# A change to a kernel

A Trainium2 kernel in raw Bass. Each change is traced through the code before it is run; then its result is given, and at the end why.

## The inputs

From the reference program:

~~~python
kernel_name = 'mk_perceiver_d1_seqx_r2_7e8c6c'
~~~

The reference program's inputs, by name, type and shape:

~~~text
x: float32 [4, 128, 1024]
ctx_2048: float32 [4, 2048, 1024]
L0_xattn_Wq: float32 [1024, 1024]
L0_xattn_bq: float32 [1024]
L0_xattn_Wkv: float32 [1024, 2048]
L0_xattn_bkv: float32 [2048]
L0_xattn_Wp: float32 [1024, 1024]
L0_xattn_bp: float32 [1024]
L0_attn_Wq: float32 [1024, 1024]
L0_attn_bq: float32 [1024]
L0_attn_Wk: float32 [1024, 1024]
L0_attn_bk: float32 [1024]
L0_attn_Wv: float32 [1024, 1024]
L0_attn_bv: float32 [1024]
L0_attn_Wo: float32 [1024, 1024]
L0_attn_bo: float32 [1024]
L0_ffn_gate_up_packed: int32 [5632, 128]
L0_ffn_gate_up_scales: float16 [8, 5632]
L0_ffn_down_packed: int32 [1024, 352]
L0_ffn_down_scales: float16 [22, 1024]
~~~

## The kernel

This version passes the check below. Parts that the changes do not touch are left out, as marked.

~~~python
from contextlib import ExitStack
import numpy as np
import concourse.bass as bass
from concourse import mybir
ALU = mybir.AluOpType
ACT = mybir.ActivationFunctionType
AX = mybir.AxisListType
F32 = mybir.dt.float32
F16 = mybir.dt.float16
U16 = mybir.dt.uint16
I32 = mybir.dt.int32
P = 128
B, S, D = 4, 128, 1024
T = B * S // P
HEADS, HD = 16, 64
KD = D // P
HALF = 512
NKV = 4 * 2048
KVT = NKV // P
X_SCALE, W_SCALE, K_SCALE = 16.0, 256.0, 64.0
# ... lines 21 to 26 left out
NB = 3
# ... lines 28 to 30 left out
NCH_UP, NCH = H_TILES // 2, H_TILES // 2 + 2 * NB
# ... lines 32 to 39 left out
def flat_bcast(row, n):
    return row.rearrange("(a n) -> a n", a=1).to_broadcast((P, n))
class Chip:
# ... lines 43 to 46 left out
        self.turn_sems, self.turns = [self.sem(f"turn_{n}") for n in ("turned", "hi", "lo")], 0
        self.row_added, self.rows_added = self.sem("row_added"), 0
        self.norm_sems, self.norms = [self.sem(f"norm_{n}") for n in ("steps", "var", "root", "rows")], 0
    def sem(self, name):
        return self.all.enter_context(self.nc.semaphore(name))
    def sb(self, ctx, name, shape, dt):
        return ctx.enter_context(self.nc.sbuf_tensor(name, shape, dt))
    def ps(self, ctx, name, shape, dt):
        return ctx.enter_context(self.nc.psum_tensor(name, shape, dt))
# ... lines 56 to 60 left out
        def _(sp):
            sp.dma_start(ident32[:], ident_d).then_inc(loaded, 16)
            sp.dma_start(x[:], x_d).then_inc(x_loaded, 16)
        @block.vector
        def _(dve):
            dve.wait_ge(loaded, 16)
            nc.vector.tensor_copy(ident16[:], ident32[:]).then_inc(made, 1)
            dve.wait_ge(made, 1)
# ... lines 69 to 71 left out
        def _(sp):
            for n in range(2):
                panels.load(sp, n)
            for dst, src in pairs:
                sp.dma_start(dst, src).then_inc(chip.rows_loaded, 16)
            for dst, src, loaded in apart:
                sp.dma_start(dst, src).then_inc(loaded, 16)
# ... lines 79 to 96 left out
class Turner:
    STEPS = 3 * T + 5
    def __init__(self, chip, ctx, banks, src, block_of, xt_hi, xt_lo, ident32, normed=None, stats=None,
                 loaded=None):
        self.nc, self.banks, self.src, self.block_of = chip.nc, banks, src, block_of
        self.xt_hi, self.xt_lo, self.ident32, self.normed, self.loaded = xt_hi, xt_lo, ident32, normed, loaded
        self.turned, self.hi_ready, self.lo_ready = chip.turn_sems
        self.step, self.var_ready, self.root_ready, self.rows_ready = chip.norm_sems
        self.units = [(t, h) for t in range(T) for h in range(2)]
        self.first, self.norms = chip.turns * len(self.units), chip.norms
# ... lines 107 to 126 left out
    def part(self, t, h):
        return slice(None), slice(4 * h, 4 * h + 4), slice(t * P, (t + 1) * P)
# ... lines 129 to 138 left out
    def vector(self, dve):
# ... lines 140 to 158 left out
        for n, (t, h) in enumerate(self.units):
            dve.wait_ge(self.hi_ready, self.first + n + 1)
            part = self.part(t, h)
# ... lines 162 to 164 left out
class WeightPanels:
    def __init__(self, chip, ctx, tag, sources, to=None):
        self.nc, self.sources = chip.nc, sources
        self.loaded = [chip.sem(f"{tag}_loaded{j}") for j in range(2)]
        self.hi_ready, self.lo_ready = chip.sem(f"{tag}_hi"), chip.sem(f"{tag}_lo")
        self.summed, self.taken = chip.sem(f"{tag}_summed"), chip.sem(f"{tag}_taken")
        self.stage = [chip.sb(ctx, f"{tag}_stage{j}", [P, KD, HALF], F32) for j in range(2)]
# ... lines 172 to 175 left out
        self.parts = [to[n] if n in to else [r[:] for r in ring[n % 2]] for n in range(len(sources))]
        self.next_load = 0
    def load(self, sp, n):
        assert n == self.next_load
        self.next_load += 1
        if n >= 2:
            sp.wait_ge(self.lo_ready, n - 1)
        sp.dma_start(self.stage[n % 2][:], self.sources[n])\
            .then_inc(self.loaded[n % 2], 16)
    def high(self, act, n):
        act.wait_ge(self.loaded[n % 2], 16 * (n // 2 + 1))
        if n >= 2 and self.in_ring[n]:
            act.wait_ge(self.summed, T * (n - 1))
        self.nc.scalar.activation(self.parts[n][0], self.stage[n % 2][:], ACT.Copy, scale=W_SCALE)\
            .then_inc(self.hi_ready, 1)
    def low(self, dve, n):
        dve.wait_ge(self.hi_ready, n + 1)
        self.nc.vector.scalar_tensor_tensor(out=self.parts[n][1], in0=self.stage[n % 2][:], scalar=W_SCALE,
# ... lines 194 to 200 stand in the diff
        acc = [chip.ps(ctx, f"{tag}_acc{n}", [P, HALF], F32) for n in range(2 * T)]
        turner = Turner(chip, ctx, acc[T:], *rows)
        block = ctx.enter_context(nc.Block())
        @block.sync
        def _(sp):
            last = splits[-1] if splits else panels.next_load - 3
            while panels.next_load < min(len(panels.sources), last + 3):
                panels.load(sp, panels.next_load)
        @block.scalar
        def _(act):
# ... lines 211 to 216 stand in the diff
            for m in split_first:
                panels.low(dve, m)
            dve.wait_ge(chip.rows_loaded, 16 * chip.loads)
            if added is not None:
                dve.wait_ge(chip.row_added, chip.rows_added + 1)
            for n in range(count):
                for t in range(T):
                    dve.wait_ge(panels.summed, T * (first + n) + t + 1)
                    nc.vector.scalar_tensor_tensor(out=out(n, t), in0=acc[T * (n % 2) + t][:], scalar=UNSCALE,
                                                   in1=addend(n, t), op0=ALU.mult,
                                                   op1=ALU.add).then_inc(panels.taken, 1)
                    if stats is not None and n == count - 1 and t > 0:
                        dve.wait_ge(panels.taken, T * (first + n) + t)
# ... lines 230 to 235 stand in the diff
        @block.tensor
        def _(pe):
            turner.tensor(pe)
            for n in range(count):
                w_hi, w_lo = panels.parts[first + n]
                pe.wait_ge(panels.lo_ready, first + n + 1)
                for t in range(T):
                    if n == 0:
                        turner.wait_tile(pe, t)
                    if n >= 2:
                        pe.wait_ge(panels.taken, T * (first + n - 2) + t + 1)
                    for k in range(KD):
                        tok = slice(t * P, (t + 1) * P)
                        for q, (a, b) in enumerate(((turner.xt_hi, w_hi), (turner.xt_hi, w_lo), (turner.xt_lo, w_hi))):
                            last = nc.tensor.matmul(acc[T * (n % 2) + t][:], a[:, k, tok], b[:, k, :],
                                                    start=(k == 0 and q == 0), stop=(k == KD - 1 and q == 2))
                    last.then_inc(panels.summed, 1)
        @block.gpsimd
        def _(pool):
            if added is not None:
                rows_, row = added
                pool.wait_ge(chip.rows_loaded, 16 * chip.loads)
                nc.gpsimd.tensor_tensor(rows_[:], rows_[:], row.unsqueeze(1).to_broadcast((P, T, D)),
                                        ALU.add).then_inc(chip.row_added, 1)
            if beside is not None:
                beside(pool)
# ... lines 262 to 269 left out
        self.amax, self.scale, self.inv = (chip.sb(ctx, f"qq_{n}", [P, T, HEADS], F32) for n in ("amax", "scale", "inv"))
# ... lines 271 to 302 left out
def keys_and_values(chip, ctx_d, rows, rows_loaded, w_hi, w_lo, bias, kt_d, v_d, vmax, ident16, queries, q_t, heads):
# ... lines 304 to 306 left out
    with ExitStack() as ctx:
        xt_hi = [chip.sb(ctx, f"kv_xthi{s}", [P, KD, P], F16) for s in range(2)]
        xt_lo = [chip.sb(ctx, f"kv_xtlo{s}", [P, KD, P], F16) for s in range(2)]
        key = [chip.sb(ctx, f"kv_key{s}", [P, D], F32) for s in range(2)]
        amax, scale, inv, scale64 = (chip.sb(ctx, f"kv_{n}", [P, HEADS], F32) for n in ("amax", "scale", "inv", "sc64"))
        parts = [chip.sb(ctx, f"kv_parts{s}", [P, HEADS, 2, HD], F16) for s in range(2)]
# ... lines 313 to 318 left out
        hi_ready, lo_ready = chip.sem("kv_xt_hi"), chip.sem("kv_xt_lo")
        summed, taken = chip.sem("kv_summed"), chip.sem("kv_taken")
# ... lines 321 to 326 left out
        block = ctx.enter_context(nc.Block())
        LAST_PAIR = KVT // 2 - 1
        STEPS = 6
# ... lines 330 to 380 left out
        def _(pe):
            def turn_queries(n):
                t, g = n // 2, n % 2
                pe.wait_ge(queries.step, 1 + 4 * T)
                if n >= 4:
                    pe.wait_ge(q_t_ready, n - 3)
                for h in range(8):
                    last = nc.tensor.transpose(q_bank[n % 4][:, h, :],
                                               queries.twice[:, t, 8 * g + h, :, :].rearrange("p c d -> p (c d)"),
                                               ident16[:])
                last.then_inc(q_turned, 1)
            def products(u, s, c):
                for k in range(KD):
                    for q, (a, b) in enumerate(((xt_hi, w_hi), (xt_hi, w_lo), (xt_lo, w_hi))):
                        last = nc.tensor.matmul(acc[c][:], a[s][:, k, :], b[:, c, k, :],
                                                start=(k == 0 and q == 0), stop=(k == KD - 1 and q == 2))
                last.then_inc(summed, 1)
            def body(i, first, last):
                for s in range(2):
                    u = 2 * i + s
                    pe.wait_ge(lo_ready, u + 1)
                    if last:
                        for n in range(T * s, T * s + T):
                            turn_queries(n)
                    for c in range(NC):
                        if not (first and s == 0):
                            pe.wait_ge(taken, NC * (u - 1) + c + 1)
                        products(u, s, c)
            each_pair(pe, body)
# ... lines 410 to 506 left out
        def _(pool):
            queries.gpsimd(pool)
# ... lines 509 to 519 left out
        at = slice(NKV * 3 // 4, tiles * P)
# ... lines 521 to 532 left out
def attend_quantised(chip, q_t, exp_scale, heads, v_scale, col, twice, o, ident32, ident16, x_d, x, stores):
    nc = chip.nc
    SLOTS = 2 * T
    SC = 1024
# ... lines 537 to 542 left out
    ORDER = (2, 3, 6, 7, 4, 0, 1, 5)
# ... lines 544 to 549 left out
    v_step, filled, copied = chip.sem("at_v_steps"), chip.sem("at_filled"), chip.sem("at_copied")
    bias_ready, bias_step, exp_done = chip.sem("at_bias_ready"), chip.sem("at_bias_steps"), chip.sem("at_exp")
    dma_turned = [chip.sem(f"at_dma_turned{j}") for j in range(2)]
    turned, out_v, out_s = chip.sem("at_turned"), chip.sem("at_out_vector"), chip.sem("at_out_scalar")
    summed, dma_summed = chip.sem("at_summed"), chip.sem("at_dma_summed")
# ... lines 555 to 557 left out
    with ExitStack() as ctx:
        magic = chip.sb(ctx, "at_magic", [P, 1], F32)
        v_room = twice[:].rearrange("p t h c d -> p (t h c d)").rearrange("p (j k d) -> p j k d", j=2, d=HD)
# ... lines 561 to 567 left out
        neg_max = [chip.sb(ctx, f"at_nmax{j}", [P, 1], F32) for j in range(2)]
        bias = [chip.sb(ctx, f"at_bias{j}", [P, 1], F32) for j in range(2)]
        part_sum = [chip.sb(ctx, f"at_psum{j}", [P, T, 2], F32) for j in range(2)]
        total = [chip.sb(ctx, f"at_total{j}", [P, T], F32) for j in range(2)]
        inv = [chip.sb(ctx, f"at_inv{j}", [P, T], F32) for j in range(2)]
# ... lines 573 to 579 left out
        score = [chip.ps(ctx, f"at_score{j}", [P, SC], F32) for j in range(2)]
        turn_banks = chip.ps(ctx, "at_turn", [P, 2, GB, P], F16)
        outp_banks = chip.ps(ctx, "at_outp", [P, 2, HALF], F32)
        turn = [turn_banks[:, j] for j in range(2)]
        outp = [outp_banks[:, j, 0:T * HD].rearrange("p (t d) -> p t d", d=HD) for j in range(2)]
        spread = [turn_banks[:].rearrange("p j b n -> p (j b n)").bitcast(F32), outp_banks[:].rearrange("p j n -> p (j n)")]
        block = ctx.enter_context(nc.Block())
# ... lines 587 to 794 left out
            def turned_out(g):
                dve.wait_ge(turned, TURNED0 + 4 * g + 2)
                dve.wait_ge(summed, SUMMED0 + 4 * (g - 1) + 2)
                nc.vector.tensor_copy(probt[1][:].bitcast(U16), turn[BANK[1]][:].bitcast(U16)).then_inc(out_v, 1)
# ... lines 799 to 855 left out
        def _(act):
# ... lines 857 to 863 left out
            def exps(i, g, n, e):
# ... lines 865 to 869 left out
                nc.scalar.activation(prob[n % 2][e], sc[n % 2][:, e * EC:(e + 1) * EC], ACT.Exp, bias=bias[n % 2][:],
                                     scale=qs_pair[j][:, t:t + 1], accum_out=part_sum[j][:, t, e:e + 1])\
                    .then_inc(exp_done, 1)
            def turned_out(g, k):
                act.wait_ge(turned, TURNED0 + 4 * g + k + 1)
                act.wait_ge(summed, SUMMED0 + 4 * (g - 1) + k + 1)
                nc.scalar.activation(probt[k][:].bitcast(U16), turn[BANK[k]][:].bitcast(U16), ACT.Copy).then_inc(out_s, 1)
# ... lines 877 to 889 left out
def rotate(nc, pool, y, step, n, cos, sin, swapped):
    for t in range(T):
        rows = heads_of(y[:, t, :])
        pairs, out = (a.rearrange("p r (i e) -> p r i e", e=2) for a in (rows, swapped[:, t]))
        table = sin.rearrange("p (i e) -> p i e", e=2)
        for e in range(2):
            nc.gpsimd.tensor_tensor(out[:, :, :, e], pairs[:, :, :, 1 - e],
                                    table[:, :, e].unsqueeze(1).to_broadcast((P, HEADS, HD // 2)),
                                    ALU.mult).then_inc(step, 1)
    pool.wait_ge(step, n + 2 * T)
    for t in range(T):
        rows = heads_of(y[:, t, :])
        nc.gpsimd.tensor_tensor(rows, rows, cos.unsqueeze(1).to_broadcast((P, HEADS, HD)),
                                ALU.mult).then_inc(step, 1)
    pool.wait_ge(step, n + 3 * T)
    for t in range(T):
        rows = heads_of(y[:, t, :])
# ... lines 907 to 1039 stand in the diff
                    act.wait_ge(inv_ready, g - 1)
                for j in range(HG):
                    nc.scalar.activation(s[g % 2][:, j, :], s[g % 2][:, j, :], ACT.Exp, bias=neg_max[g % 2][:, j:j + 1],
                                         accum_out=total[g % 2][:, j:j + 1]).then_inc(exps_done, 1)
            def turned_out(g):
# ... lines 1045 to 1058 stand in the diff
    return (ALU.logical_shift_left, bits) if bits >= 0 else (ALU.logical_shift_right, -bits)
class FeedLoads:
    LOADS = [(0, 1), (1, 4), (4, 8), (8, 12), (12, 16), (16, NCH)]
    def __init__(self, chip, words, scale, words_d, scales_d):
        self.words, self.scale, self.words_d, self.scales_d = words, scale, words_d, scales_d
# ... lines 1064 to 1066 left out
        return next(n for n, (lo, hi) in enumerate(self.LOADS) if lo <= c < hi)
    def words_of(self, c):
        return self.words[:, (c // 4) % 2, c % 4, :]
    def load(self, sp, n):
        lo, hi = self.LOADS[n]
        sp.dma_start(self.words[:, (lo // 4) % 2, lo % 4:lo % 4 + hi - lo, :], self.words_d[:, lo:hi, :])\
            .then_inc(self.words_loaded[n], 16)
    def load_scales(self, sp):
        for k in range(GROUPS):
            sp.dma_start(self.scale[k * GROUP_ROWS:(k + 1) * GROUP_ROWS, :, :].rearrange("p c n -> p (c n)"),
                         self.scales_d[k].rearrange("c n -> (c n)").rearrange("(a n) -> a n", a=1)
                         .to_broadcast((GROUP_ROWS, NSC * HALF))).then_inc(self.raw_loaded, 16)
class Weights:
    STEPS = 11
    def __init__(self, chip, tag, scale, mag, sign, coarse, fine, hi, lo):
        self.nc, self.scale, self.mag, self.sign = chip.nc, scale, mag, sign
        self.coarse, self.fine, self.hi, self.lo = coarse, fine, hi, lo
        self.step, self.ready = chip.sem(f"{tag}_steps"), chip.sem(f"{tag}_ready")
    def scales_of(self, c):
        half, b = divmod(c - NCH_UP, NB)
        first = c if c < NCH_UP else NCH_UP + half * (NB - 1 + SLOTS_LAST) + b
# ... lines 1088 to 1092 left out
    def make(self, dve, c, words, freed, count):
        nc, at = self.nc, self.STEPS * c
        first, slots = self.scales_of(c)
        scale = self.scale[:, first:first + slots, :]
# ... lines 1097 to 1115 left out
        for part, dst in ((coarse, self.hi[c % 2]), (fine, self.lo[c % 2])):
            if self.short(c):
                four = [v.rearrange("p (k e) n -> p k e n", e=2) for v in (dst, codes)]
                nc.vector.tensor_tensor(four[0][:, 0:2], four[1][:, 0:2],
                                        part[:, 0:3:2, :].unsqueeze(1).to_broadcast((P, 2, 2, HALF)),
                                        ALU.mult).then_inc(self.ready, 1)
                nc.vector.tensor_tensor(four[0][:, 2:4, 0, :], four[1][:, 2:4, 0, :],
                                        part[:, 1:2, :].to_broadcast((P, 2, HALF)), ALU.mult).then_inc(self.ready, 1)
# ... lines 1124 to 1128 left out
def project_and_feed_forward(chip, panels, first, feed, room, o, x, row, ident32, out_d):
    nc = chip.nc
    QC = 2
    COLS = QC * P
    BLOCK = WORD // QC
    down = [(half, b) for half in range(2) for b in range(NB)]
    LOADS = feed.LOADS
    UP_OUT = 1.0 / (X_SCALE * SC_SCALE * NIB_SCALE)
    DOWN_OUT = 1.0 / (H_SCALE * SC_SCALE * NIB_SCALE)
# ... lines 1138 to 1143 stand in the diff
            return both[:, 0], both[:, 1]
        pair0, pair1 = halves_of(panels.stage[0][:]), halves_of(panels.stage[1][:])
        o_hi, o_lo = pair0
        (w_hi0, w_lo0), (w_hi1, w_lo1) = panels.parts[first], panels.parts[first + 1]
        h_hi, h_lo = (pair1[0], w_hi0, w_lo0), (pair1[1], w_hi1, w_lo1)
        xt_hi = chip.sb(ctx, "f_xthi", [P, KD, T * P], F16)
        xt_lo = chip.sb(ctx, "f_xtlo", [P, KD, T * P], F16)
# ... lines 1151 to 1153 left out
        stats = chip.sb(ctx, "ff_stats", [P, T, 2, nc.vector.BN_STATS_DIM], F32)
        aggr = chip.sb(ctx, "ff_aggr", [P, T, nc.vector.BN_AGGR_DIM], F32)
        ln_small = chip.sb(ctx, "ff_ln_small", [P, 4, T], F32)
        scale = feed.scale
# ... lines 1158 to 1163 left out
        o_turned, o_hi_ready, o_lo_ready = (chip.sem(f"wo_{n}") for n in ("turned", "hi", "lo"))
        wo_summed, wo_taken, row_added = chip.sem("wo_summed"), chip.sem("wo_taken"), chip.sem("wo_row_added")
        stat_step, aggr_step, var_ready = chip.sem("ln_stats"), chip.sem("ln_aggr"), chip.sem("ln_var")
        ln_root_ready, ln_step, rows_ready = chip.sem("ln_root"), chip.sem("ln_steps"), chip.sem("ln_rows")
        x_turned, x_hi_ready, x_lo_ready = (chip.sem(f"ff_x_{n}") for n in ("turned", "hi", "lo"))
        scaled = chip.sem("ff_scaled")
        summed, sig_ready, hid_step = chip.sem("ff_summed"), chip.sem("ff_sig"), chip.sem("ff_hid_steps")
        hid_ready, h_hi_ready, h_lo_ready = chip.sem("ff_hid"), chip.sem("ff_h_hi"), chip.sem("ff_h_lo")
        taken, squared, mean_ready = chip.sem("ff_y"), chip.sem("ff_squared"), chip.sem("ff_mean")
        root_ready, norm_step = chip.sem("ff_root"), chip.sem("ff_norm_steps")
        out_ready, stored = chip.sem("ff_out"), chip.sem("ff_stored")
        block = ctx.enter_context(nc.Block())
        def blocks(n):
            return dn_acc[n % 4][:].rearrange("p (k n) -> p k n", n=P)
        def part(t, h):
            return slice(None), slice(4 * h, 4 * h + 4), slice(t * P, (t + 1) * P)
        @block.sync
        def _(sp):
            for n in range(3, len(LOADS)):
                sp.wait_ge(weights.ready, weights.made(LOADS[n][0] - 4))
                feed.load(sp, n)
            for t in range(T):
                sp.wait_ge(out_ready, t + 1)
                sp.dma_start(out_d[t], y[:, t, :]).then_inc(stored, 16)
            sp.wait_ge(stored, 16 * T)
        @block.tensor
        def _(pe):
            def turn_o(n):
                t, h = units[n]
                if n >= 4:
                    pe.wait_ge(o_lo_ready, n - 3)
                for k in range(4):
# ... lines 1196 to 1204 stand in the diff
                    for q, (a, b) in enumerate(((o_hi, w_hi), (o_hi, w_lo), (o_lo, w_hi))):
                        last = nc.tensor.matmul(acc[t % 2][n][:], a[:, k, tok], b[:, k, :],
                                                start=(k == 0 and q == 0), stop=(k == KD - 1 and q == 2))
                last.then_inc(wo_summed, 1)
            def turn_x(n):
# ... lines 1210 to 1214 left out
                else:
                    pe.wait_ge(x_lo_ready, n - 3)
                for k in range(4):
                    last = nc.tensor.transpose(dn_acc[n % 4][:, k * P:(k + 1) * P], by_nibble(o, t, 4 * h + k), ident32[:])
# ... lines 1219 to 1229 stand in the diff
            turn_x(2 * T - 1)
            pe.wait_ge(x_lo_ready, 2 * T)
            pe.wait_ge(wo_taken, 2 * T)
            for c in range(NCH_UP):
                weights.wait(pe, c)
                w_hi, w_lo = weights.hi[c % 2], weights.lo[c % 2]
                for j in range(QC):
                    if c:
                        pe.wait_ge(hid_ready, QC * (c - 1) + j + 1)
                    for g in range(2):
                        cols = slice(g * COLS + j * P, g * COLS + (j + 1) * P)
# ... lines 1241 to 1244 left out
                    last.then_inc(summed, 1)
# ... lines 1246 to 1260 left out
        def _(dve):
# ... lines 1262 to 1275 left out
            def hidden(c, j):
# ... lines 1277 to 1282 left out
                nc.vector.scalar_tensor_tensor(out=hid[j][:], in0=acc[j][1][:], scalar=UP_OUT * H_SCALE,
                                               in1=sig[j][:], op0=ALU.mult, op1=ALU.mult).then_inc(hid_ready, 1)
            def take(half, t):
                dve.wait_ge(summed, UP_SUMMED + T * (NB * half + NB - 1) + t + 1)
                nc.vector.tensor_scalar(y[:, t, half * HALF:(half + 1) * HALF], halves[half][t][:], DOWN_OUT, None,
                                        ALU.mult).then_inc(taken, 1)
            def finish(t):
                dve.wait_ge(squared, t + 1)
                total, var, root, tmp, rstd = (small[:, k, t:t + 1] for k in range(5))
                nc.vector.tensor_scalar(var, total, 1.0 / D, RMS_EPS, ALU.mult, ALU.add).then_inc(mean_ready, 1)
                dve.wait_ge(mean_ready, t + 1)
                rsqrt_steps(nc, dve, norm_step, 5 * t, root_ready, t + 1, var, root, tmp, rstd)
                nc.vector.scalar_tensor_tensor(out=y[:, t, :], in0=y[:, t, :], scalar=rstd, in1=x[:, t, :],
                                               op0=ALU.mult, op1=ALU.add).then_inc(out_ready, 1)
            def low_o(n):
                dve.wait_ge(o_hi_ready, n + 1)
                at = part(*units[n])
                nc.vector.scalar_tensor_tensor(out=o_lo[at], in0=blocks(n), scalar=X_SCALE, in1=o_hi[at],
# ... lines 1301 to 1312 stand in the diff
                var, root, tmp, rstd = (ln_small[:, k, t:t + 1] for k in range(4))
                dve.wait_ge(aggr_step, t + 1)
                nc.vector.tensor_scalar(var, aggr[:, t, 1:2], LN_EPS, None, ALU.add).then_inc(var_ready, 1)
                dve.wait_ge(var_ready, t + 1)
                rsqrt_steps(nc, dve, ln_step, 5 * t, ln_root_ready, t + 1, var, root, tmp, rstd)
                dve.wait_ge(o_turned, 2 * T)
                nc.vector.tensor_scalar(o[:, t, :], x[:, t, :], aggr[:, t, 0:1], rstd, ALU.subtract, ALU.mult)\
                    .then_inc(rows_ready, 1)
            def low_x(n):
                dve.wait_ge(x_hi_ready, n + 1)
                at = part(*units[n])
                nc.vector.scalar_tensor_tensor(out=xt_lo[at], in0=blocks(n), scalar=X_SCALE, in1=xt_hi[at],
# ... lines 1325 to 1337 stand in the diff
            low_x(2 * T - 1)
            make(1)
            for c in range(NCH_UP):
# ... lines 1341 to 1354 left out
        def _(act):
            def hidden(c, j):
                act.wait_ge(summed, QC * c + j + 1)
                if c:
                    act.wait_ge(hid_ready, QC * (c - 1) + j + 1)
                nc.scalar.activation(sig[j][:], acc[j][0][:], ACT.Sigmoid, scale=UP_OUT).then_inc(sig_ready, 1)
# ... lines 1361 to 1363 left out
            def high_o(n):
                act.wait_ge(o_turned, n + 1)
                nc.scalar.activation(o_hi[part(*units[n])], blocks(n), ACT.Copy, scale=X_SCALE).then_inc(o_hi_ready, 1)
            def root(t):
                act.wait_ge(var_ready, t + 1)
                nc.scalar.activation(ln_small[:, 1, t:t + 1], ln_small[:, 0, t:t + 1], ACT.Sqrt).then_inc(ln_root_ready, 1)
            def high_x(n):
                act.wait_ge(x_turned, n + 1)
# ... lines 1372 to 1377 stand in the diff
            for t in range(T):
                root(t)
                if t:
# ... lines 1381 to 1387 left out
            for t in range(T):
                act.wait_ge(taken, T + t + 1)
# ... lines 1390 to 1395 left out
        def _(pool):
            pool.wait_ge(feed.row_loaded, 16)
            nc.gpsimd.tensor_tensor(x[:], x[:], row.unsqueeze(1).to_broadcast((P, T, D)), ALU.add).then_inc(row_added, 1)
            for c in range(NCH_UP):
                for j in range(QC):
                    b, k = divmod(QC * c + j, WORD)
                    pool.wait_ge(h_hi_ready, QC * c + j + 1)
                    nc.gpsimd.tensor_tensor(h_lo[b][:, k, :], hid[j][:], h_hi[b][:, k, :], ALU.subtract).then_inc(h_lo_ready, 1)
# ... lines 1404 to 1407 left out
def build(nc, a, out_d):
    chip = Chip(nc)
# ... lines 1410 to 1414 left out
    def cols(n):
        return slice(n * HALF, (n + 1) * HALF)
    with chip.all, ExitStack() as whole:
        ident32 = chip.sb(whole, "ident32", [P, P], F32)
        ident16 = chip.sb(whole, "ident16", [P, P], F16)
# ... lines 1420 to 1423 left out
        with ExitStack() as cross:
            q_t = chip.sb(cross, "q_t", [P, HEADS, T * P], F16)
# ... lines 1426 to 1431 left out
            with ExitStack() as c:
# ... lines 1433 to 1435 left out
                rows = [chip.sb(c, f"kv_rows{s}", [P, KD, P], F32) for s in range(2)]
                ctx_loaded = [chip.sem(f"kv_rows_loaded{s}") for s in range(2)]
                q = o
                with ExitStack() as cc:
# ... lines 1440 to 1443 left out
                    bias = chip.sb(cc, "q_bias", [P, D], F32)
                    xt_hi, xt_lo = q_t[:, 0:KD, :], q_t[:, KD:2 * KD, :]
# ... lines 1446 to 1455 left out
        stats = row_stats_of(chip, whole)
        with ExitStack() as c:
            bias = chip.sb(c, "bias", [P, 4, D], F32)
            tables = chip.sb(c, "rope_tables", [P, 2, HD], F32)
            mask = chip.sb(c, "mask", [P, P], F32)
            panels = WeightPanels(chip, c, "wt", [h for w in ("wp", "wq2", "wk2", "wv2", "wo") for h in halves(a[w])])
            WORDS_AT = 8 * D + NSC * HALF // 2
            space = chip.sb(c, "space", [P, WORDS_AT + 4 * D], F32)
            def rows_at(n):
                return space[:, n:n + T * D].rearrange("p (t n) -> p t n", n=D)
            def part_at(at, shape, dt, **sizes):
                return space[:, at:at + shape[0]].bitcast(dt).rearrange(shape[1], **sizes)
# ... lines 1468 to 1474 stand in the diff
                    **{name: bias[:, 1 + n, 0:SLOTS_LAST * HALF // 2].bitcast(F16).rearrange("p (m n) -> p m n", n=HALF)
                       for n, name in enumerate(("coarse", "fine"))}}
            feed = FeedLoads(chip, part_at(WORDS_AT, (4 * D, "p (j k n) -> p j k n"), I32, j=2, n=HALF),
# ... lines 1478 to 1483 stand in the diff
                        (tables[:], a["rope"].rearrange("c p d -> p c d")), (mask[:], a["mask"]))
            project(chip, "pp", panels, 0, 2, (0, 1), ((2,), ()), (o, natural, xt_hi, xt_lo, ident32),
                    lambda n, t: x[:, t, cols(n)], lambda n, t: x[:, t, cols(n)], added=(x, bias[:, 0, :]),
                    stats=(stats, x))
            with ExitStack() as cc:
                swapped = chip.sb(cc, "rope_swapped", [P, T, HEADS, HD], F32)
                rope_step = chip.sem("rope_steps")
                def rotate_both(pool):
                    steps = 0
# ... lines 1493 to 1503 stand in the diff
           L0_ffn_gate_up_packed, L0_ffn_gate_up_scales, L0_ffn_down_packed, L0_ffn_down_scales):
    import concourse.bacc as bacc
    from concourse.bass_utils import run_bass_kernel_spmd
    pos = np.arange(S, dtype=np.float32)[:, None]
# ... lines 1508 to 1511 left out
    mask = np.where(np.triu(np.ones((S, S), bool), k=1), np.float32(-1e30), np.float32(0.0)).astype(np.float32)
    tiles, lanes = np.arange(H_TILES)[:, None], np.arange(P)[None, :]
    full = WORD * (tiles // WORD * P + lanes) + tiles % WORD
    last = INNER - LAST * P + (tiles - (NB - 1) * WORD) // 2 * (2 * P) + 2 * lanes + tiles % 2
# ... lines 1516 to 1557 left out
~~~

## The check

Each version is built for the chip and then run in the instruction-level simulator with its race detector on. The run must end, and the outputs must be finite and agree with the reference within bounds. A version can fail by a data race, a semaphore race, a deadlock, NaN or inf, wrong values, a read of memory that it has not written, or a refusal by the build. The simulator fills memory that was never written with NaN and refuses most reads of bytes that still belong to an earlier tile. The race detector takes semaphore waits and drains, with what follows from them, as order. Queue order serves between TensorE's matmuls and transposes, except in the row-tile case below; on another engine it does not order a compute instruction's write after an earlier compute instruction's read, whatever the distance. It also counts as data races, when nothing orders them, two engines on one PSUM bank and 32-partition quadrant, reads included; two matmuls from different row tiles of one tiling mode into one bank and quadrant; and two Pool instructions in which different Q7 cores both read or both write the same 16 partitions, the cores being counted from each operand's start partition. A wait on an engine's compute instruction covers its earlier compute instructions. Most reads of SBUF or PSUM bytes last written under another tensor's name are refused, padding included.

## Change 1, to the kernel above

~~~diff
--- before.py
+++ after.py
@@ -194,7 +194,7 @@
                                             in1=self.parts[n][0], op0=ALU.mult,
                                             op1=ALU.subtract).then_inc(self.lo_ready, 1)
 def project(chip, tag, panels, first, count, split_first, split_after, rows, addend, out, added=None, beside=None,
-            stats=None):
+            stats=None, after=None):
     nc = chip.nc
     splits = list(split_first) + [m for n in range(count) for m in split_after[n]]
     with ExitStack() as ctx:
@@ -211,6 +211,8 @@
             turner.scalar(act)
             for m in splits:
                 panels.high(act, m)
+            if after is not None:
+                after[1](act)
         @block.vector
         def _(dve):
             turner.vector(dve)
@@ -230,6 +232,8 @@
                         row_stats(nc, chip.norm_sems[0], *stats, t - 1)
                 for m in split_after[n]:
                     panels.low(dve, m)
+                if after is not None and n == after[0]:
+                    after[2](dve)
             dve.wait_ge(panels.taken, T * (first + count))
             if stats is not None:
                 row_stats(nc, chip.norm_sems[0], *stats, T - 1)
@@ -907,133 +911,156 @@
         nc.gpsimd.tensor_tensor(rows, rows, swapped[:, t], ALU.add).then_inc(step, 1)
     pool.wait_ge(step, n + 4 * T)
     return n + 4 * T
-def attend_causal(chip, y_q, y_k, y_v, mask, o, ident32, q_t, panels, split, feed, row):
+def attend_causal(chip, y_q, y_k, y_v, mask, o, ident32, ident16, q_parts, v_parts, spare, feed, row):
     nc = chip.nc
-    turned, q_out, k_out = chip.sem("ca_turned"), chip.sem("ca_q_out"), chip.sem("ca_k_out")
-    scored, masked, maxed = chip.sem("ca_scored"), chip.sem("ca_masked"), chip.sem("ca_maxed")
-    exps_done, p_turned, p_out = chip.sem("ca_exp"), chip.sem("ca_p_turned"), chip.sem("ca_p_out")
+    y_turned, hi_ready, lo_ready = (chip.sem(f"ca_{n}") for n in ("turned", "hi", "lo"))
+    v_step, v_split, p_hi_ready, p_split = (chip.sem(f"ca_{n}") for n in ("v_steps", "v_split", "p_hi", "p_split"))
+    scored, masked = chip.sem("ca_scored"), chip.sem("ca_masked")
+    max_found, maxed = chip.sem("ca_max_found"), chip.sem("ca_maxed")
+    exps_done, p_turned = chip.sem("ca_exp"), chip.sem("ca_p_turned")
+    p_out = [chip.sem("ca_p_out_scalar"), chip.sem("ca_p_out_vector")]
     summed, inv_ready, o_ready = chip.sem("ca_summed"), chip.sem("ca_inv"), chip.sem("ca_o")
     HG = 4
+    PART, LN_PROB = X_SCALE, float(np.log(1024.0))
     groups = [(t, c) for t in range(T) for c in range(HEADS // HG)]
     G = len(groups)
+    units = [(t, h, q) for t in range(T) for h in range(2) for q in range(2)]
     def head_of(c, j):
         return 2 * HG * (c // 2) + 2 * j + c % 2
     with ExitStack() as ctx:
-        k_t = chip.sb(ctx, "ca_kt", [P, KD, T * P], F32)
-        s = [chip.sb(ctx, f"ca_s{j}", [P, HG, P], F32) for j in range(2)]
-        p_t = [chip.sb(ctx, f"ca_pt{j}", [P, HG, P], F32) for j in range(2)]
+        k_parts = [chip.sb(ctx, f"ca_k{n}", [P, KD, T * P], F16) for n in ("hi", "lo")]
+        parts = (q_parts, k_parts)
+        rooms = [spare[:, n, :].rearrange("p (j h n) -> p j h n", j=2, n=P) for n in range(3)]
+        s = [rooms[0][:, j] for j in range(2)]
+        p_parts = [rooms[1][:, j].bitcast(F16).rearrange("p h (e n) -> p (h e) n", e=2) for j in range(2)]
+        p_t = [rooms[2][:, j].bitcast(F16).rearrange("p h (e n) -> p (h e) n", e=2) for j in range(2)]
         neg_max = [chip.sb(ctx, f"ca_nm{j}", [P, HG], F32) for j in range(2)]
         total = [chip.sb(ctx, f"ca_tot{j}", [P, HG], F32) for j in range(2)]
         inv = [chip.sb(ctx, f"ca_inv{j}", [P, HG], F32) for j in range(2)]
-        with ExitStack() as tctx:
-            bq = [chip.ps(tctx, f"ca_bq{n}", [P, 4, P], F32) for n in range(2)]
-            bk = [chip.ps(tctx, f"ca_bk{n}", [P, 4, P], F32) for n in range(2)]
-            block = tctx.enter_context(nc.Block())
-            units = [(t, h) for t in range(T) for h in range(2)]
-            @block.tensor
-            def _(pe):
-                for n, (t, h) in enumerate(units):
-                    if n >= 2:
-                        pe.wait_ge(q_out, n - 1)
-                        pe.wait_ge(k_out, n - 1)
-                    for y, bank in ((y_q, bq), (y_k, bk)):
-                        for k in range(4):
-                            at = (4 * h + k) * P
-                            last = nc.tensor.transpose(bank[n % 2][:, k, :], y[:, t, at:at + P], ident32[:])
-                    last.then_inc(turned, 1)
-            @block.scalar
-            def _(act):
-                for n, (t, h) in enumerate(units):
-                    act.wait_ge(turned, n + 1)
-                    nc.scalar.activation(q_t[:, 4 * h:4 * h + 4, t * P:(t + 1) * P], bq[n % 2][:], ACT.Copy)\
-                        .then_inc(q_out, 1)
-            @block.vector
-            def _(dve):
-                for n, (t, h) in enumerate(units):
-                    dve.wait_ge(turned, n + 1)
-                    nc.vector.tensor_copy(k_t[:, 4 * h:4 * h + 4, t * P:(t + 1) * P], bk[n % 2][:])\
-                        .then_inc(k_out, 1)
-                dve.wait_ge(k_out, len(units))
+        y_bank = [chip.ps(ctx, f"ca_y{n}", [P, 4, P], F32) for n in range(2)]
         score = [chip.ps(ctx, f"ca_score{n}", [P, HG, P], F32) for n in range(2)]
-        turn = [chip.ps(ctx, f"ca_turn{n}", [P, HG, P], F32) for n in range(2)]
+        turn = [chip.ps(ctx, f"ca_turn{n}", [P, 2 * HG, P], F16) for n in range(2)]
         outp = [chip.ps(ctx, f"ca_outp{n}", [P, HG, P], F32) for n in range(2)]
         block = ctx.enter_context(nc.Block())
+        def part(n, e):
+            t, h, q = units[n]
+            return parts[q][e][:, 4 * h:4 * h + 4, t * P:(t + 1) * P]
         @block.sync
         def _(sp):
             sp.dma_start(*row).then_inc(feed.row_loaded, 16)
+            sp.wait_ge(y_turned, len(units))
             feed.load(sp, 0)
             feed.load_scales(sp)
             feed.load(sp, 1)
             feed.load(sp, 2)
         @block.tensor
         def _(pe):
+            def turn_rows(n):
+                t, h, q = units[n]
+                if n >= 2:
+                    pe.wait_ge(lo_ready, n - 1)
+                for k in range(4):
+                    at = (4 * h + k) * P
+                    last = nc.tensor.transpose(y_bank[n % 2][:, k, :], (y_q, y_k)[q][:, t, at:at + P], ident32[:])
+                last.then_inc(y_turned, 1)
             def scores(g):
                 t, c = groups[g]
+                pe.wait_ge(lo_ready, 4 * t + 2 * (c // 2) + 2)
                 if g >= 2:
                     pe.wait_ge(masked, g - 1)
+                rows, tok = slice(HD * (c % 2), HD * (c % 2) + HD), slice(t * P, (t + 1) * P)
                 for j in range(HG):
-                    h = head_of(c, j)
-                    rows, tok = slice(HD * (h % 2), HD * (h % 2) + HD), slice(t * P, (t + 1) * P)
-                    last = nc.tensor.matmul(score[g % 2][:, j, :], q_t[rows, h // 2, tok], k_t[rows, h // 2, tok],
-                                            start=True, stop=True)
+                    at = head_of(c, j) // 2
+                    for n, (a, b) in enumerate(((0, 0), (0, 1), (1, 0))):
+                        last = nc.tensor.matmul(score[g % 2][:, j, :], q_parts[a][rows, at, tok], k_parts[b][rows, at, tok],
+                                                start=(n == 0), stop=(n == 2))
                 last.then_inc(scored, 1)
             def turns(g):
-                pe.wait_ge(exps_done, HG * (g + 1))
+                pe.wait_ge(p_split, g + 1)
                 if g >= 2:
-                    pe.wait_ge(p_out, g - 1)
-                for j in range(HG):
-                    last = nc.tensor.transpose(turn[g % 2][:, j, :], s[g % 2][:, j, :], ident32[:])
+                    pe.wait_ge(p_out[g % 2], g // 2)
+                for n in range(2 * HG):
+                    last = nc.tensor.transpose(turn[g % 2][:, n, :], p_parts[g % 2][:, n, :], ident16[:])
                 last.then_inc(p_turned, 1)
             def sums(g):
                 t, c = groups[g]
-                pe.wait_ge(p_out, g + 1)
+                if c >= 2:
+                    pe.wait_ge(v_split, t + 1)
+                pe.wait_ge(p_out[g % 2], g // 2 + 1)
                 if g >= 2:
                     pe.wait_ge(o_ready, g - 1)
                 for j in range(HG):
-                    h = head_of(c, j)
-                    last = nc.tensor.matmul(outp[g % 2][:, j, 0:HD], p_t[g % 2][:, j, :], y_v[:, t, h * HD:(h + 1) * HD],
-                                            start=True, stop=True)
+                    at = slice(head_of(c, j) * HD, (head_of(c, j) + 1) * HD)
+                    for n, (a, b) in enumerate(((0, 0), (0, 1), (1, 0))):
+                        last = nc.tensor.matmul(outp[g % 2][:, j, 0:HD], p_t[g % 2][:, a * HG + j, :], v_parts[b][:, t, at],
+                                                start=(n == 0), stop=(n == 2))
                 last.then_inc(summed, 1)
+            for n in range(3):
+                turn_rows(n)
             scores(0)
+            turn_rows(3)
             for g in range(G):
                 if g + 1 < G:
                     scores(g + 1)
+                if g + 4 < len(units):
+                    turn_rows(g + 4)
                 turns(g)
                 if g >= 1:
                     sums(g - 1)
             sums(G - 1)
         @block.vector
         def _(dve):
+            def low_rows(n):
+                dve.wait_ge(hi_ready, n + 1)
+                nc.vector.scalar_tensor_tensor(out=part(n, 1), in0=y_bank[n % 2][:], scalar=PART, in1=part(n, 0),
+                                               op0=ALU.mult, op1=ALU.subtract).then_inc(lo_ready, 1)
             def masks(g):
                 dve.wait_ge(scored, g + 1)
                 if g >= 2:
-                    dve.wait_ge(p_turned, g - 1)
-                nc.vector.scalar_tensor_tensor(out=s[g % 2][:], in0=score[g % 2][:], scalar=HD ** -0.5,
+                    dve.wait_ge(p_split, g - 1)
+                nc.vector.scalar_tensor_tensor(out=s[g % 2], in0=score[g % 2][:], scalar=HD ** -0.5 / (PART * PART),
                                                in1=mask[:].unsqueeze(1).to_broadcast((P, HG, P)), op0=ALU.mult,
                                                op1=ALU.add).then_inc(masked, 1)
                 dve.wait_ge(masked, g + 1)
-                nc.vector.tensor_reduce(neg_max[g % 2][:], s[g % 2][:], AX.X, ALU.max, negate=True).then_inc(maxed, 1)
+                nc.vector.tensor_reduce(neg_max[g % 2][:], s[g % 2], AX.X, ALU.max, negate=True)\
+                    .then_inc(max_found, 1)
+                dve.wait_ge(max_found, g + 1)
+                nc.vector.tensor_scalar(neg_max[g % 2][:], neg_max[g % 2][:], LN_PROB, None, ALU.add).then_inc(maxed, 1)
+            def turned_out(g):
+                dve.wait_ge(p_turned, g + 1)
+                if g >= 2:
+                    dve.wait_ge(summed, g - 1)
+                nc.vector.tensor_copy(p_t[g % 2].bitcast(U16), turn[g % 2][:].bitcast(U16)).then_inc(p_out[1], 1)
             def outputs(g):
                 t, c = groups[g]
                 dve.wait_ge(summed, g + 1)
                 nc.vector.reciprocal(inv[g % 2][:], total[g % 2][:]).then_inc(inv_ready, 1)
                 dve.wait_ge(inv_ready, g + 1)
-                nc.vector.tensor_tensor(
-                    o[:, t, :].rearrange("p (c h e d) -> p c h e d", h=HG, e=2, d=HD)[:, c // 2, :, c % 2, :],
-                    outp[g % 2][:, :, 0:HD], inv[g % 2][:].unsqueeze(2).to_broadcast((P, HG, HD)),
-                    ALU.mult).then_inc(o_ready, 1)
+                nc.vector.scalar_tensor_tensor(
+                    out=o[:, t, :].rearrange("p (c h e d) -> p c h e d", h=HG, e=2, d=HD)[:, c // 2, :, c % 2, :],
+                    in0=outp[g % 2][:, :, 0:HD], scalar=1.0 / PART,
+                    in1=inv[g % 2][:].unsqueeze(2).to_broadcast((P, HG, HD)),
+                    op0=ALU.mult, op1=ALU.mult).then_inc(o_ready, 1)
+            for n in range(3):
+                low_rows(n)
             masks(0)
+            low_rows(3)
             for g in range(G):
-                if g == G // 2:
-                    panels.low(dve, split)
                 if g + 1 < G:
                     masks(g + 1)
+                if g + 4 < len(units):
+                    low_rows(g + 4)
+                if g % 2:
+                    turned_out(g)
                 if g >= 1:
                     outputs(g - 1)
             outputs(G - 1)
             dve.wait_ge(o_ready, G)
         @block.scalar
         def _(act):
+            def high_rows(n):
+                act.wait_ge(y_turned, n + 1)
+                nc.scalar.activation(part(n, 0), y_bank[n % 2][:], ACT.Copy, scale=PART).then_inc(hi_ready, 1)
             def exps(g):
                 act.wait_ge(maxed, g + 1)
                 if g >= 2:
@@ -1045,14 +1072,39 @@
                 act.wait_ge(p_turned, g + 1)
                 if g >= 2:
                     act.wait_ge(summed, g - 1)
-                nc.scalar.activation(p_t[g % 2][:], turn[g % 2][:], ACT.Copy).then_inc(p_out, 1)
+                nc.scalar.activation(p_t[g % 2].bitcast(U16), turn[g % 2][:].bitcast(U16), ACT.Copy).then_inc(p_out[0], 1)
+            for n in range(4):
+                high_rows(n)
             exps(0)
             for g in range(G):
                 if g + 1 < G:
                     exps(g + 1)
-                turned_out(g)
-                if g == G // 4:
-                    panels.high(act, split)
+                if g + 4 < len(units):
+                    high_rows(g + 4)
+                if g % 2 == 0:
+                    turned_out(g)
+        @block.gpsimd
+        def _(pool):
+            def split_values(t):
+                half = slice(HALF, D)
+                nc.gpsimd.tensor_scalar(y_v[:, t, half], y_v[:, t, half], PART, None, ALU.mult).then_inc(v_step, 1)
+                pool.wait_ge(v_step, 2 * t + 1)
+                nc.gpsimd.tensor_copy(v_parts[0][:, t, half], y_v[:, t, half]).then_inc(v_step, 1)
+                pool.wait_ge(v_step, 2 * t + 2)
+                nc.gpsimd.tensor_tensor(v_parts[1][:, t, half], y_v[:, t, half], v_parts[0][:, t, half], ALU.subtract)\
+                    .then_inc(v_split, 1)
+            def split_probabilities(g):
+                pool.wait_ge(exps_done, HG * (g + 1))
+                if g >= 2:
+                    pool.wait_ge(p_turned, g - 1)
+                hi, lo = p_parts[g % 2][:, 0:HG, :], p_parts[g % 2][:, HG:2 * HG, :]
+                nc.gpsimd.tensor_copy(hi, s[g % 2]).then_inc(p_hi_ready, 1)
+                pool.wait_ge(p_hi_ready, g + 1)
+                nc.gpsimd.tensor_tensor(lo, s[g % 2], hi, ALU.subtract).then_inc(p_split, 1)
+            for t in range(T):
+                split_values(t)
+            for g in range(G):
+                split_probabilities(g)
 MAGNITUDE, SIGN = 0x0E000E00, 0x80008000 - (1 << 32)
 COARSE = 0xFFFCFFFC - (1 << 32)
 def shift_of(bits):
@@ -1138,6 +1190,9 @@
     UP_SUMMED = QC * NCH_UP
     y = o
     units = [(t, h) for t in range(T) for h in range(2)]
+    ORDER = [(0, 0), (1, 0), (0, 1), (1, 1)] + [(t, n) for t in range(2, T) for n in range(2)]
+    def done(t, n):
+        return ORDER.index((t, n)) + 1
     with ExitStack() as ctx:
         def halves_of(tile):
             both = tile.rearrange("p k n -> p (k n)").bitcast(F16).rearrange("p (q k n) -> p q k n", q=2, n=HALF)
@@ -1196,9 +1251,10 @@
                     last = nc.tensor.transpose(dn_acc[n % 4][:, k * P:(k + 1) * P], natural(o, t, 4 * h + k), ident32[:])
                 last.then_inc(o_turned, 1)
             def products(t, n):
+                pe.wait_ge(panels.lo_ready, first + n + 1)
                 pe.wait_ge(o_lo_ready, 2 * t + 2)
                 if t >= 2:
-                    pe.wait_ge(wo_taken, 2 * (t - 2) + n + 1)
+                    pe.wait_ge(wo_taken, done(t - 2, n))
                 w_hi, w_lo = panels.parts[first + n]
                 tok = slice(t * P, (t + 1) * P)
                 for k in range(KD):
@@ -1219,11 +1275,9 @@
                 last.then_inc(x_turned, 1)
             for n in range(len(units)):
                 turn_o(n)
-            pe.wait_ge(panels.lo_ready, first + 2)
-            for t in range(T):
-                for n in range(2):
-                    products(t, n)
-                if t:
+            for t, n in ORDER:
+                products(t, n)
+                if n == 1 and t:
                     turn_x(2 * t - 2)
                     turn_x(2 * t - 1)
             turn_x(2 * T - 2)
@@ -1301,12 +1355,12 @@
                                                op0=ALU.mult, op1=ALU.subtract).then_inc(o_lo_ready, 1)
             def take_x(t, n):
                 cols = slice(n * HALF, (n + 1) * HALF)
-                dve.wait_ge(wo_summed, 2 * t + n + 1)
+                dve.wait_ge(wo_summed, done(t, n))
                 nc.vector.scalar_tensor_tensor(out=x[:, t, cols], in0=acc[t % 2][n][:], scalar=UNSCALE,
                                                in1=x[:, t, cols], op0=ALU.mult, op1=ALU.add).then_inc(wo_taken, 1)
             def normalise(t):
                 for n in range(2):
-                    dve.wait_ge(wo_taken, 2 * t + n + 1)
+                    dve.wait_ge(wo_taken, done(t, n))
                     nc.vector.bn_stats(stats[:, t, n, :], x[:, t, n * HALF:(n + 1) * HALF]).then_inc(stat_step, 1)
                 dve.wait_ge(stat_step, 2 * t + 2)
                 nc.vector.bn_aggr(aggr[:, t, :], stats[:, t, :, :]).then_inc(aggr_step, 1)
@@ -1325,13 +1379,15 @@
                                                op0=ALU.mult, op1=ALU.subtract).then_inc(x_lo_ready, 1)
             for n in range(len(units)):
                 low_o(n)
+                if n == 3:
+                    panels.low(dve, first + 1)
             make(0)
             dve.wait_ge(row_added, 1)
-            for t in range(T):
-                take_x(t, 0)
-                take_x(t, 1)
-                normalise(t)
-                if t:
+            for t, n in ORDER:
+                take_x(t, n)
+                if n == 1:
+                    normalise(t)
+                if n == 1 and t:
                     low_x(2 * t - 2)
                     low_x(2 * t - 1)
             low_x(2 * T - 2)
@@ -1372,6 +1428,8 @@
                 nc.scalar.activation(xt_hi[part(*units[n])], blocks(n), ACT.Copy, scale=X_SCALE).then_inc(x_hi_ready, 1)
             for n in range(len(units)):
                 high_o(n)
+                if n == 3:
+                    panels.high(act, first + 1)
             act.wait_ge(feed.raw_loaded, 16 * GROUPS)
             nc.scalar.activation(scale[:, 0, :], scale[:, 0, :], ACT.Copy, scale=SC_SCALE).then_inc(scaled, 1)
             nc.scalar.activation(scale[:, 1:NSC, :], scale[:, 1:NSC, :], ACT.Copy, scale=SC_SCALE).then_inc(scaled, 1)
@@ -1468,7 +1526,6 @@
             both = space[:, 4 * D:8 * D].bitcast(F16).rearrange("p (q k n) -> p q k n", q=2, n=HALF)
             xt_hi, xt_lo = both[:, 0], both[:, 1]
             y_v, y_q, y_k = rows_at(0), rows_at(9 * D), rows_at(13 * D)
-            q_t = space[:, 4 * D:8 * D].rearrange("p (k n) -> p k n", n=T * P)
             room = {"mag": part_at(0, (2 * D, "p (k n) -> p k n"), I32, n=HALF),
                     "sign": part_at(2 * D, (2 * D, "p (k n) -> p k n"), I32, n=HALF),
                     "hi": xt_hi, "lo": xt_lo,
@@ -1478,6 +1535,9 @@
                              part_at(8 * D, (NSC * HALF // 2, "p (c n) -> p c n"), F16, n=HALF),
                              a["words"], a["scales"])
             y = [y_q, y_k, y_v]
+            v_room = panels.stage[0][:].rearrange("p k n -> p (k n)").bitcast(F16)\
+                .rearrange("p (q t n) -> p q t n", q=2, n=D)
+            v_parts = (v_room[:, 0], v_room[:, 1])
             start_loads(chip, panels, (bias[:, 0, :], flat_bcast(a["bp"], D)),
                         (bias[:, 1, :], flat_bcast(a["bq2"], D)), (bias[:, 2, :], flat_bcast(a["bk2"], D)),
                         (bias[:, 3, :], flat_bcast(a["bv2"], D)),
@@ -1493,11 +1553,25 @@
                     for w in range(2):
                         pool.wait_ge(panels.taken, T * (2 + 2 * w + 2))
                         steps = rotate(nc, pool, y[w], rope_step, steps, tables[:, 0, :], tables[:, 1, :], swapped)
+                v_hi_ready, v_lo_ready = chip.sem("v_hi_ready"), chip.sem("v_lo_ready")
+                def values_high(act):
+                    act.wait_ge(panels.lo_ready, 9)
+                    for t in range(T):
+                        act.wait_ge(panels.taken, T * 6 + t + 1)
+                        nc.scalar.activation(v_parts[0][:, t, 0:HALF], y_v[:, t, 0:HALF], ACT.Copy, scale=X_SCALE)\
+                            .then_inc(v_hi_ready, 1)
+                def values_low(dve):
+                    for t in range(T):
+                        dve.wait_ge(v_hi_ready, t + 1)
+                        nc.vector.scalar_tensor_tensor(out=v_parts[1][:, t, 0:HALF], in0=y_v[:, t, 0:HALF], scalar=X_SCALE,
+                                                       in1=v_parts[0][:, t, 0:HALF], op0=ALU.mult,
+                                                       op1=ALU.subtract).then_inc(v_lo_ready, 1)
                 project(chip, "ps", panels, 2, 6, (3,), ((4,), (5,), (6,), (7,), (8,), ()),
                         (o, natural, xt_hi, xt_lo, ident32, x, stats), lambda n, t: bias[:, 1 + n // 2, cols(n % 2)],
-                        lambda n, t: y[n // 2][:, t, cols(n % 2)], beside=rotate_both)
-            attend_causal(chip, y_q, y_k, y_v, mask, o, ident32, q_t, panels, 9, feed,
-                          (bias[:, 0, :], flat_bcast(a["bo"], D)))
+                        lambda n, t: y[n // 2][:, t, cols(n % 2)], beside=rotate_both,
+                        after=(4, values_high, values_low))
+            attend_causal(chip, y_q, y_k, y_v, mask, o, ident32, ident16, (xt_hi, xt_lo), v_parts,
+                          bias[:, 1:4, :], feed, (bias[:, 0, :], flat_bcast(a["bo"], D)))
             project_and_feed_forward(chip, panels, 8, feed, room, o, x, bias[:, 0, :], ident32, out_d)
 def kernel(x, ctx_2048, L0_xattn_Wq, L0_xattn_bq, L0_xattn_Wkv, L0_xattn_bkv, L0_xattn_Wp, L0_xattn_bp,
            L0_attn_Wq, L0_attn_bq, L0_attn_Wk, L0_attn_bk, L0_attn_Wv, L0_attn_bv, L0_attn_Wo, L0_attn_bo,
~~~

### Trace

Step 1. The hunks, in order.
- `project` gains `after`. ACT runs `after[1](act)` after its splits, and DVE runs `after[2](dve)` when n equals `after[0]`.
- `attend_causal` is rewritten. Its PSUM is y_bank, score, turn and outp, two of each. New semaphores include hi_ready, lo_ready, v_step, v_split, p_hi_ready, p_split, max_found and two p_out. s, p_parts and p_t move into `spare`, and Pool gets a block.
- ACT's loop now interleaves `high_rows`, and `turned_out` is shared between ACT (even g) and DVE (odd g).
- `project_and_feed_forward` gains `ORDER` and `done`, and takes in panel first + 1 = 9 through `high` and `low`.
- `build` drops q_t there, adds v_room over `panels.stage[0]` and adds `values_high` and `values_low`.

Step 2. Sizes. T = 4·128/128 = 4, so `units` has 4·2·2 = 16 entries and `groups` has G = 16. y_bank is [P, 4, 128] F32 = 2 KiB, score and outp are the same, and turn is [P, 8, 128] F16 = 2 KiB. Two of each make 8 banks, which is exactly the PSUM of a partition. Each of the three rooms in `spare` is 1024 words = 2·4·128. The F16 bitcast of one [4, 128] F32 piece is [4, 256], rearranged to [8, 128]. v_room is 8·512 F32 = 8192 F16 = 2·4·1024. The shapes agree.

Step 3. Do `values_high` and `values_low` overwrite a live stage? `splits[-1]` is 8, so sync loads up to panel 9. Panel 8 is in stage[0] and panel 9 in stage[1]. `act.wait_ge(panels.lo_ready, 9)` means that `low(8)` has finished reading stage[0]. Panel 6 carries the first half of y_v, and `panels.taken >= T * 6 + t + 1` is its store for tile t. DVE calls `values_low` at n = 4, after issuing that panel's four takes and `low(8)`, so ACT's waits are met without DVE's later work. No cycle forms, and v_hi_ready reaches 4.

Step 4. Are the row tiles and accumulation groups in `scores` legal? c % 2 equals g % 2, so score[0] sees only rows 0 to 63 and score[1] only rows 64 to 127. Different row tiles therefore stay in different banks. Each j runs its three matmuls start to stop before the next j, so groups in one bank are not interleaved; the Trainium skill's PSUM page says a first_mm clears bits and not data, so finished columns survive. The index `head_of(c, j) // 2` is 4·(c // 2) + j, which matches the `4 * h` slices.

Step 5. Does `scores(g)` wait for the right unit? Unit (t, h, q) has index 4t + 2h + q, and both q are needed, hence 4t + 2h + 2. `scores(0)` waits for 2, `scores(2)` for 4, `scores(14)` for 16. PE issues unit 15 in iteration 11 and `scores(14)` in iteration 13. PE's own order holds.

Step 6. The start of the three queues, run by hand.
PE: turn_rows(0), (1), (2) (needs lo_ready 1), scores(0) (lo_ready 2), turn_rows(3) (lo_ready 2).
ACT: high_rows(0) to (3), so hi_ready = 4, then exps(0) on maxed 1.
DVE: low_rows(0) to (2), masks(0), low_rows(3) on hi_ready 4. lo_ready becomes 4.
All of this can run: high_rows(3) needs y_turned 4, which needs only lo_ready 2.

Step 7. Iteration g = 0.
PE: scores(1), turn_rows(4) (lo_ready 3), turns(0) on p_split 1.
ACT: exps(1) on maxed 2, high_rows(4), giving hi_ready = 5, then turned_out(0) on p_turned 1.
DVE: masks(1), low_rows(4) on hi_ready 5. g % 2 is 0, and `if g >= 1` is false, so neither turned_out nor outputs runs. inv_ready is still 0.
Pool splits group 0 after exps_done 4, so p_split reaches 1 and turns(0) runs. This iteration completes.

Step 8. Iteration g = 1. Question: can ACT and DVE both get through now that the new row work sits between the old calls?
ACT's order is `exps(g + 1)`, then `high_rows(g + 4)`: exps(2) first, then high_rows(5). The body of `exps` has `act.wait_ge(maxed, g + 1)`, then `if g >= 2:` as the last line of the hunk's context, and the next kernel line is `act.wait_ge(inv_ready, g - 1)`. So exps(2) needs maxed 3 and inv_ready 1.
DVE's order is masks(2), low_rows(5), turned_out(1), outputs(0). masks(2) needs scored 3 and p_split 1. PE gives scores(2) in its iteration 1 with lo_ready 4 and masked 1, so masks(2) runs and maxed reaches 3.
low_rows(5) then executes `dve.wait_ge(hi_ready, n + 1)`, which is hi_ready 6. Only high_rows(5) brings hi_ready from 5 to 6, and it stands behind exps(2) on ACT.
exps(2) waits for inv_ready 1. The only increment of inv_ready is the reciprocal in `outputs`, and outputs(0) stands behind low_rows(5) on DVE.
ACT waits for DVE's outputs(0), and DVE waits for ACT's high_rows(5). Both queues are in program order, so neither can go round the other. The cycle is closed.

Step 9. Is there another source for either count? high_rows increments once per call, with calls 0 to 4 made by then, so 5 is the most. inv_ready is made in `attend_causal` and is incremented nowhere else. The timing of PE, Pool or DMA does not enter. The stall occurs on every schedule, and the sync queue stays behind y_turned 16 as well.

Step 10. Does something fail earlier?
- Pool's `split_values` uses v_step 2t + 1 and 2t + 2 between its own instructions, touches only the second half of y_v, and has no PSUM operand.
- `split_probabilities` waits for p_hi_ready before the subtract.
- The p_out copies into p_t are U16 from PSUM to SBUF, a read that may have any dtype.
- low_rows reads y_bank after hi_ready, so ACT and DVE do not meet on a bank, and PE waits for lo_ready before reusing it.
- values_low's v_lo_ready has no waiter, but DVE's later `panels.taken` wait at the end of `project` covers it.
- score is rewritten only after `masked`.

No fault appears ahead of the stall.

Step 11. The later places, briefly. `ORDER` with T = 4 gives done(0,0) = 1, done(1,0) = 2, done(0,1) = 3 and done(1,1) = 4, and from t = 2 on it equals 2t + n + 1. PE and DVE walk the same order. `panels.high(act, first + 1)` needs summed 4·8 = 32 at most, which the eight panels of `project` supply. These places look sound but lie beyond the stall.

Step 12. Weighing. The one finding is certain and depends on no unseen line: exps(2) holds ACT for inv_ready 1 while low_rows(5) holds DVE for hi_ready 6. The forecast is a deadlock in the causal attention block at its second loop trip.

Verdict before the run: it deadlocks (chance of passing: 3 in 100).

### Result

The version deadlocked.

~~~text
DeadlockException: Deadlock detected!
simulate(): machine quiescent with 18 timeline(s) still parked — deadlock:
  Core 0: DVE waits for ACT, ACT waits for DVE.
  The program has branches, so an instruction said to be still to come may never run.
  Core 0: DVE is stuck at I-14292 (TensorScalarPtr, kernel.py:1015): ca_hi (Sem186) is 5 and must be >= 6. ACT I-14523 (Activat
~~~

## Trying a fix

Step 8 found this fault. The message's `ca_hi` is 5 and must be >= 6: that is DVE in low_rows(5), whose missing count is ACT's high_rows(5). The ACT half is cut after "Activat"; Step 8 supplies it as exps(2) on inv_ready 1. A repair must issue high_rows before exps.

~~~diff
--- before.py
+++ after.py
@@ -1078,8 +1078,8 @@
             exps(0)
             for g in range(G):
+                if g + 4 < len(units):
+                    high_rows(g + 4)
                 if g + 1 < G:
                     exps(g + 1)
-                if g + 4 < len(units):
-                    high_rows(g + 4)
                 if g % 2 == 0:
                     turned_out(g)
~~~

high_rows(g + 4) needs only y_turned g + 5, and PE reaches that turn through scores(g + 1) and lo_ready g + 3, none of which needs exps(g + 1). DVE then passes low_rows(g + 4) and outputs(g - 1), so inv_ready g arrives for exps(g + 1). Every count, tile and bank stays as it was. The remaining risk is a second fault behind the stall, in the value split, the shared rooms or ORDER. Chance of passing: 84 in 100.

The patched version passed the check.

The run confirms the swap: the cycle is gone, and nothing behind it failed the check; the patched version was not run on a chip. It cures the fault and keeps the whole change, giving up only that exps(g + 1) can start ahead of high_rows(g + 4). "A repair must issue high_rows before exps" is too strong: by the printed waits, putting `low_rows(g + 4)` after `outputs(g - 1)` on DVE also opens the cycle. That place was not run.

## Why change 1 failed

The deciding rule is that each queue meets its waits in program order, so an increment placed behind a blocked wait does not come before that wait is met, and when two blocked waits each need the increment placed behind the other, neither is ever met. The Trainium skill's PSUM page calls the ScalarE and VectorE queues strict FIFO, so a chip would hang too (not run). Before the change, the row turning had a block of its own ahead of the group loops, so no wait for a turned row stood in front of `outputs`.

The trace in hindsight. Step 8 decided it, and step 9's count matches the message. The first result shows that nothing stops the run ahead of the stall, which step 10 argued. Step 11's view of `ORDER` and panel 9 lay beyond the stall; the patched version leaves those lines as they are and passes. Step 8 relied on `act.wait_ge(inv_ready, g - 1)`, which is printed in the kernel listing, not on an unseen line.

To carry over. When new work is interleaved into loops on two in-order engines, walk the trips with real counts until every guarded wait and call has been live (here the stall is met at g = 1; the trip g = 0 completes), and check that a new wait on one engine does not stand ahead of an increment that the other engine needs before it can satisfy that wait.
